# A change to a kernel

A Trainium2 kernel in Tile for eight cores. Each change is traced through the code before it is run; then its result is given, and at the end why.

## The inputs

From the reference program:

~~~python
kernel_name = 'mk_vit_tower_postln_d1_tok_img768_r4_d61e68'
~~~

The reference program's inputs, by name, type and shape, before any split over the cores:

~~~text
x: bfloat16 [64, 224, 224, 3]
L0_tok_W: bfloat16 [192, 768]
L0_tok_b: bfloat16 [192]
L0_tok_cls_token: bfloat16 [1, 1, 192]
L0_tok_pos_embed: bfloat16 [1, 197, 192]
L0_attn_w_in: bfloat16 [768, 192]
L0_attn_w_conv: bfloat16 [384, 1, 4]
L0_attn_w_xproj: bfloat16 [33, 384]
L0_attn_w_dt: bfloat16 [384, 1]
L0_attn_b_dt: bfloat16 [384]
L0_attn_a_log: bfloat16 [384, 16]
L0_attn_d_param: bfloat16 [384]
L0_attn_w_out: bfloat16 [192, 384]
L0_ffn_W_qkv: bfloat16 [576, 192]
L0_ffn_b_qkv: bfloat16 [576]
L0_ffn_W_gate: bfloat16 [8, 192]
L0_ffn_b_gate: bfloat16 [8]
L0_ffn_A: bfloat16 [8, 16, 192]
L0_ffn_B_lora: bfloat16 [8, 576, 16]
L0_ffn_W_proj: bfloat16 [192, 192]
L0_ffn_b_proj: bfloat16 [192]
~~~

## The kernel

This version passes the check below. Parts that the changes do not touch are left out, as marked.

~~~python
from concourse import mybir
BF = mybir.dt.bfloat16
F32 = mybir.dt.float32
F16 = mybir.dt.float16
F32R = mybir.dt.float32r
AL = mybir.AluOpType
AF = mybir.ActivationFunctionType
AX = mybir.AxisListType
NIMG = 8
T = 197
TP = 198
KA, KB = 116, 82
SHIFT = 24.0
LO, HI = 1e-30, 1e24
QS = (0, 98)
KW = (98, 99)
def input_shard_spec():
    return {"x": (("core_a", "core_b", "hbm"), None, None, None)}
def kernel(tc, ins, outs):
    nc = tc.nc
    out = outs[0]
    mm, tr = nc.tensor.matmul, nc.tensor.transpose
    V, S, G = nc.vector, nc.scalar, nc.gpsimd
    from contextlib import ExitStack
    with ExitStack() as st:
        cp = st.enter_context(tc.sbuf_pool(name="cp", bufs=1))
        wk = st.enter_context(tc.sbuf_pool(name="wk", bufs=2))
        w4 = st.enter_context(tc.sbuf_pool(name="w4", bufs=4))
        pu = st.enter_context(tc.psum_pool(name="pu", bufs=2))
        py = st.enter_context(tc.psum_pool(name="py", bufs=1))
# ... lines 31 to 33 left out
        def psf(p, n):
            t = pm.tile([128, 512], F32, name="mm", tag="mm")
            return t[:p, :n]
        def psb(p, n):
            t = pm.tile([128, 1024], BF, name="mb", tag="mm")
            return t[:p, :n]
        def psh(p, n):
            t = pm.tile([128, 1024], F16, name="mh", tag="mm")
            return t[:p, :n]
        x = ins["x"]
        xts = {}
        def load_x(b):
            for h in range(2):
                eng = nc.scalar if (b, h) == (1, 0) else nc.sync
                t = wk.tile([98, 768], BF, name="xt", tag="xt", bufs=4)
                src = x[b, h * 112:(h + 1) * 112, :, :].rearrange("(i r) (j w) c -> i j r (w c)", r=16, w=16)
                for i in range(7):
                    eng.dma_start(out=t[i * 14:(i + 1) * 14, :].rearrange("p (r q) -> p r q", r=16), in_=src[i])
                xts[b, h] = t
        wtok = ld.tile([96, 2, 768], BF, name="wtok")
        nc.scalar.dma_start(out=wtok[:], in_=ins["L0_tok_W"].rearrange("(m p) k -> p m k", p=96))
        load_x(0)
        load_x(1)
        pos = ld.tile([99, 2, 192], BF, name="pos")
        for h in range(2):
            nc.gpsimd.dma_start(out=pos[:, h, :], in_=ins["L0_tok_pos_embed"][0, QS[h]:QS[h] + 99, :])
        tokb = ld.tile([96, 2], BF, name="tokb")
        nc.gpsimd.dma_start(out=tokb[:], in_=ins["L0_tok_b"].rearrange("(m p) -> p m", p=96))
        clsT = ld.tile([96, 2], BF, name="clsT")
        nc.gpsimd.dma_start(out=clsT[:], in_=ins["L0_tok_cls_token"][0, 0, :].rearrange("(m p) -> p m", p=96))
        win = ld.tile([128, 6, 192], BF, name="win")
        nc.sync.dma_start(out=win[:], in_=ins["L0_attn_w_in"].rearrange("(j p) k -> p j k", p=128))
        wcv = ld.tile([128, 3, 4], BF, name="wcv")
        nc.gpsimd.dma_start(out=wcv[:], in_=ins["L0_attn_w_conv"].rearrange("(j p) o k -> p j (o k)", p=128))
        wxp = ld.tile([33, 384], BF, name="wxp")
        nc.gpsimd.dma_start(out=wxp[:], in_=ins["L0_attn_w_xproj"][:, :])
        wdtb = ld.tile([128, 3], BF, name="wdtb")
        nc.gpsimd.dma_start(out=wdtb[:], in_=ins["L0_attn_w_dt"].rearrange("(j p) o -> p (j o)", p=128))
        bdt = cp.tile([128, 3], BF, name="bdt")
        nc.gpsimd.dma_start(out=bdt[:], in_=ins["L0_attn_b_dt"].rearrange("(j p) -> p j", p=128))
        alog = ld.tile([128, 3, 16], BF, name="alog")
        nc.gpsimd.dma_start(out=alog[:], in_=ins["L0_attn_a_log"].rearrange("(j p) n -> p j n", p=128))
        dpar = ld.tile([128, 3], BF, name="dpar")
        nc.gpsimd.dma_start(out=dpar[:], in_=ins["L0_attn_d_param"].rearrange("(j p) -> p j", p=128))
        wout = ld.tile([96, 2, 384], BF, name="wout")
        nc.sync.dma_start(out=wout[:], in_=ins["L0_attn_w_out"].rearrange("(m p) k -> p m k", p=96))
        wqkv = ld.tile([96, 6, 192], BF, name="wqkv")
        nc.sync.dma_start(out=wqkv[:], in_=ins["L0_ffn_W_qkv"].rearrange("(m p) k -> p m k", p=96))
        wg = ld.tile([8, 192], BF, name="wg")
        nc.sync.dma_start(out=wg[:], in_=ins["L0_ffn_W_gate"][:, :])
        la = ld.tile([128, 192], BF, name="la")
        nc.sync.dma_start(out=la[:], in_=ins["L0_ffn_A"].rearrange("n r d -> (n r) d"))
        lb = ld.tile([96, 6, 8, 16], BF, name="lb")
        for j in range(6):
            nc.sync.dma_start(out=lb[:, j], in_=ins["L0_ffn_B_lora"][:, j * 96:(j + 1) * 96, :].rearrange("n p r -> p n r"))
        wpj = ld.tile([96, 2, 192], BF, name="wpj")
        nc.sync.dma_start(out=wpj[:], in_=ins["L0_ffn_W_proj"].rearrange("(m p) k -> p m k", p=96))
        ones = ld.tile([128, 128], BF, name="ones")
        V.memset(ones[:], 1.0)
        ident = cp.tile([128, 128], BF, name="ident")
        G.affine_select(out=ident[:], in_=ones[:], pattern=[[-1, 128]], compare_op=AL.is_equal, fill=0.0, base=0, channel_multiplier=1)
        identf = cp.tile([128, 128], F32, name="identf")
        V.tensor_copy(identf[:], ident[:])
        identh = cp.tile([128, 128], F16, name="identh")
        V.tensor_copy(identh[:], ident[:])
        identr = cp.tile([128, 128], F32R, name="identr")
        V.tensor_copy(identr[:], ident[:])
        identc = cp.tile([128, 96], BF, name="identc")
        V.memset(identc[96:128], 0.0)
        V.tensor_copy(identc[:96], ident[:96, :96])
        mhalf = cp.tile([128, 2], F32, name="mhalf")
        V.memset(mhalf[:], -0.5)
        onesf = cp.tile([99, 1], F32, name="onesf")
        V.memset(onesf[:], 1.0)
        sht = cp.tile([128, 1], F32, name="sht")
        V.memset(sht[:], -SHIFT)
        wtr = ld.tile([96, 2, 768], BF, name="wtr")
        for m in range(2):
            eng = V if m == 0 else G
            eng.tensor_copy(wtr[:, m].rearrange("p (q c) -> p c q", c=3), wtok[:, m].rearrange("p (c q) -> p c q", c=3))
        wtT = cp.tile([128, 6, 192], BF, name="wtT")
        for g in range(2):
            ps = psb(128, 576)
            for kk in range(3):
                for m in range(2):
                    k = g * 3 + kk
                    tr(ps[:, kk * 192 + m * 96: kk * 192 + m * 96 + 96], wtr[:, m, k * 128:(k + 1) * 128], ident[:96, :96])
            S.copy(wtT[:, g * 3:(g + 1) * 3, :].rearrange("p a b -> p (a b)"), ps)
        posT = cp.tile([96, 2, T], F32, name="posT")
        ps = psb(96, 400).rearrange("p (m t) -> p m t", m=2)
        for m in range(2):
            for h in range(2):
                tr(ps[:, m, QS[h]:QS[h] + KW[h]], pos[:KW[h], h, m * 96:(m + 1) * 96], ident[:KW[h], :KW[h]])
        tokbf = cp.tile([96, 2], F32, name="tokbf")
        V.tensor_copy(tokbf[:], tokb[:])
        for m in range(2):
            V.tensor_scalar(posT[:, m, 1:], ps[:, m, 1:T], tokbf[:, m:m + 1], None, op0=AL.add)
            V.tensor_tensor(posT[:, m, 0:1], ps[:, m, 0:1], clsT[:, m:m + 1], op=AL.add)
        wcvf = ld.tile([128, 3, 4], F32, name="wcvf")
        V.tensor_copy(wcvf[:], wcv[:])
        dgC = cp.tile([128, 3, 4, 128], F32R, name="dgC")
        for j in range(3):
            for k in range(4):
                G.tensor_scalar(dgC[:, j, k, :], ident[:], wcvf[:, j, k:k + 1], 0.5, op0=AL.mult, op1=AL.mult)
        wiT = cp.tile([128, 2, 768], BF, name="wiT")
        V.memset(wiT[96:128], 0.0)
        for m in range(2):
            ps = psb(96, 768)
            for j in range(6):
                tr(ps[:, j * 128:(j + 1) * 128], win[:, j, m * 96:(m + 1) * 96], ident[:])
            S.copy(wiT[:96, m, 0:384], ps[:, 0:384])
            S.mul(wiT[:96, m, 384:768], ps[:, 384:768], 0.5)
        wdt = cp.tile([128, 3], F32, name="wdt")
        V.tensor_copy(wdt[:], wdtb[:])
        onesh = cp.tile([33, 128], F16, name="onesh")
        V.memset(onesh[:], 1.0)
        wxf = cp.tile([128, 3, 80], F32R, name="wxf")
        V.tensor_scalar(wxf[:], ones[:, 0:80].unsqueeze(1).to_broadcast([128, 3, 80]), 0.0, None, op0=AL.mult)
        ps = psb(128, 108).rearrange("p (j k) -> p j k", j=3)
        for j in range(3):
            tr(ps[:, j, :33], wxp[:, j * 128:(j + 1) * 128], ident[:33, :33])
        V.tensor_copy(wxf[:, :, 32:33], ps[:, :, 0:1])
        V.tensor_copy(wxf[:, :, 0:16], ps[:, :, 1:17])
        V.tensor_copy(wxf[:, :, 64:80], ps[:, :, 17:33])
        amat = cp.tile([128, 3, 16], F32, name="amat")
        S.activation(amat[:], alog[:], AF.Exp)
        V.tensor_scalar(amat[:], amat[:], -1.0, None, op0=AL.mult)
        dparf = cp.tile([128, 3], F32, name="dparf")
        V.tensor_copy(dparf[:], dpar[:])
        dgD = cp.tile([128, 3, 128], F32R, name="dgD")
        for j in range(3):
            V.tensor_scalar(dgD[:, j, :], ident[:], dparf[:, j:j + 1], None, op0=AL.mult)
        xT = [cp.tile([128, 6, 2, T], BF, name=f"xT{p}") for p in range(1)]
        ab = [cp.tile([128, 2, 4, TP], F32, name=f"ab{p}") for p in range(3)]
        h1T = [cp.tile([128, 2, T], F16, name=f"h1T{p}") for p in range(3)]
        for t in xT:
            G.memset(t[:, :, :, 0:1], 0.0)
        for t in ab:
            G.memset(t[:, :, :, 0:1], 0.0)
        for t in h1T:
            G.memset(t[96:128], 0.0)
            G.memset(t[96:97], 1.0)
        hhs = [cp.tile([128, 2, 2, TP], BF, name=f"hh{p}") for p in range(3)]
        hls = [cp.tile([128, 2, 2, TP], BF, name=f"hl{p}") for p in range(3)]
# ... lines 178 to 180 left out
        x0r = [cp.tile([128, 2, 4 + TP], F32R, name=f"x0r{p}") for p in range(2)]
        for t in x0r:
            V.tensor_scalar(t[:, :, 0:4], ones[:, 0:8].rearrange("p (a b) -> p a b", a=2), 0.0, None, op0=AL.mult)
        Mp = [[cp.tile([128, 16, k], F16, name=f"M{p}{k}") for k in (KA, KB)] for p in range(4)]
        dTp = [cp.tile([128, 4, 384], F16, name=f"dT{p}") for p in range(2)]
# ... lines 186 to 191 left out
        W = {}
        woT = cp.tile([128, 3, 192], F32R, name="woT")
        wq = cp.tile([128, 2, 2, 12, 32], BF, name="wq")
        wv = cp.tile([128, 2, 12, 17], BF, name="wv")
        blq = cp.tile([128, 2, 12, 32], BF, name="blq")
        blv = cp.tile([128, 12, 17], BF, name="blv")
        wga = cp.tile([128, 2, 136], BF, name="wga")
        wpT = cp.tile([96, 2, 192], BF, name="wpT")
        rI = cp.tile([128, 192], BF, name="rI")
# ... lines 201 to 208 left out
        PE, ACT, DVE, POOL = range(4)
        free_at = [0.0] * 4
        ends = {}
        banks = [0.0] * 3
        LAT = 130.0
        WIN = 50.0
        def B(eng, cost, after=None, al=0, fr=0, tag=None, lag=0.0):
            return (eng, cost, after, al, fr, tag, lag)
        class Stream:
            def __lt__(self, o):
                return False
            def __init__(self, gen, bonus=0.0):
                self.gen, self.bonus, self.prev, self.held = gen, bonus, (0.0, -1), 0
                self.spec = next(gen)
# ... lines 223 to 243 left out
            def go(self, t):
                eng, cost, after, al, fr, tag, lag = self.spec
                if al:
                    banks.remove(min(banks))
                end = t + cost
                free_at[eng] = end
                self.prev = (end, eng)
                if fr:
                    banks.append(end)
                if tag is not None:
                    ends[tag] = (end + lag, eng)
                self.spec = next(self.gen, None)
        def schedule(streams):
            while streams:
                ready = [(q.start(), q) for q in streams]
                ready = [(t, q) for t, q in ready if t is not None]
                t0, q0 = min(ready, key=lambda v: v[0])
                best = max((q.bonus, -t, q) for t, q in ready if t <= t0 + WIN and q.spec[0] == q0.spec[0])
                best = (0, -best[1], best[2])
                best[2].go(best[1])
                streams = [q for q in streams if q.spec is not None]
        def late_setup():
# ... lines 266 to 295 left out
            nc.sync.dma_start(out=wga[96:97, 1, 0:8], in_=ins["L0_ffn_b_gate"].rearrange("(o n) -> o n", o=1))
            ps = psb(96, 272).rearrange("p (m k) -> p m k", m=2)
            for m in range(2):
                tr(ps[:, m, 0:8], wg[:, m * 96:(m + 1) * 96], ident[:8, :8])
                tr(ps[:, m, 8:136], la[:, m * 96:(m + 1) * 96], ident[:])
            S.copy(wga[:96], ps)
            yield B(ACT, 900, al=1, fr=1)
            ps = psb(96, 384).rearrange("p (m k) -> p m k", m=2)
            for m in range(2):
                for j in range(2):
                    tr(ps[:, m, j * 96:(j + 1) * 96], wpj[:, j, m * 96:(m + 1) * 96], ident[:96, :96])
            S.copy(wpT[:], ps)
            nc.sync.dma_start(out=rI[96:97, :], in_=ins["L0_ffn_b_proj"].rearrange("(o n) -> o n", o=1))
            yield B(ACT, 900, al=1, fr=1)
        def fl(ap):
            return ap.rearrange("p b t -> p (b t)")
        def front(p, r):
            first = [("U", 24 * (p - 1))] if p > 0 else []
            if p > 2:
                first.append(("op", 2 * (p - 3) + 1))
            for bb in range(2):
                for h in range(2):
                    xt = xts[2 * p + bb, h]
                    yield B(PE, 300, after=first, al=1)
                    ps = psb(128, 588).rearrange("p (k t) -> p k t", k=6)
                    for k in range(6):
                        tr(ps[:, k, :], xt[:, k * 128:(k + 1) * 128], ident[:98, :98])
                    yield B(ACT, 541, fr=1)
                    S.copy(xT[0][:, :, bb, 1 + h * 98:1 + h * 98 + 98], ps)
            if p < 3:
                load_x(2 * p + 2)
                load_x(2 * p + 3)
            hh, hl = hhs[p % 3], hls[p % 3]
            r.update(hh=hh, hl=hl)
            hf, pss = [], []
            for m in range(2):
                yield B(PE, 1020, al=1)
                ps = psf(96, 394)
                for k in range(6):
                    mm(ps, wtT[:, k, m * 96:(m + 1) * 96], xT[0][:, k].rearrange("p b t -> p (b t)"), start=(k == 0), stop=(k == 5))
                yield B(DVE, 480, fr=1, tag=("hf", p, m))
                f = wk.tile([96, 2, T], F32, name="hf", tag="th", bufs=2)
                V.tensor_tensor(f[:], ps.rearrange("p (b t) -> p b t", b=2), posT[:, m:m + 1, :].to_broadcast([96, 2, T]), op=AL.add)
                yield B(ACT, 422)
                S.copy(hh[:96, m, :, 0:T], f[:])
                yield B(POOL, 883, tag=("hh", p))
                G.tensor_tensor(hl[:96, m, :, 0:T], f[:], hh[:96, m, :, 0:T], op=AL.subtract)
            yield from mamba_in(p, r)
        def inproj(r, c):
            ps = psf(128, 2 * TP)
            i = 0
            for t in (r["hh"], r["hl"]):
                for m in range(2):
                    mm(ps, wiT[:, m, c * 128:(c + 1) * 128], fl(t[:, m]), start=(i == 0), stop=(i == 3))
                    i += 1
            return ps
        def zgate(p, r):
            r["zs"] = [None] * 3
            for j in range(3):
                yield B(PE, 670, after=[None, ("U", 24 * p)] + ([("yz", p - 1, j)] if p > 0 else []), al=1)
                ps = inproj(r, 3 + j)
                yield B(ACT, 381)
                th = wk.tile([128, 2 * TP], F32, name="tz", tag="tz", bufs=1)
                S.activation(th[:], ps, AF.Tanh)
                yield B(DVE, 480, fr=1, tag=("zs", p, j))
                zs = wk.tile([128, 2, TP], F32, name="zs", tag="zs", bufs=3)
                V.scalar_tensor_tensor(fl(zs[:]), th[:], 1.0, ps, op0=AL.add, op1=AL.mult)
                r["zs"][j] = zs
        def mamba_in(p, r):
            xs, pi, pc, th = ([None] * 3 for _ in range(4))
            def xin(j):
                pi[j] = inproj(r, j)
            def xev(j):
                S.copy(x0r[j % 2][:, :, 4:], pi[j].rearrange("p (b t) -> p b t", b=2))
            def conv(j):
                pc[j] = psf(128, 2 * TP)
                for k in range(4):
                    mm(pc[j], dgC[:, j, k, :], x0r[j % 2][:, :, 1 + k:1 + k + TP], start=(k == 0), stop=(k == 3))
            def tanh(j):
                th[j] = wk.tile([128, 2 * TP], F32, name="th", tag="th", bufs=2)
                S.activation(th[j][:], pc[j], AF.Tanh)
            def gate(j):
                xs[j] = wk.tile([128, 2, TP], F32R, name="xs", tag="xs", bufs=5)
                V.scalar_tensor_tensor(fl(xs[j][:]), th[j][:], 1.0, pc[j], op0=AL.add, op1=AL.mult)
            def b(what, j, dep):
                f, eng, cost, al, fr = dict(xin=(xin, PE, 670, 1, 0), xev=(xev, ACT, 381, 0, 1), conv=(conv, PE, 670, 1, 0),
                                            tanh=(tanh, ACT, 381, 0, 0), gate=(gate, DVE, 480, 0, 1))[what]
                return f, B(eng, cost, after=[dep], al=al, fr=fr, tag=(what, p, j))
            for what, j, dep in (("xin", 0, ("hh", p)), ("xev", 0, ("xin", p, 0)), ("xin", 1, ("hh", p)), ("conv", 0, ("xev", p, 0)),
                                 ("xev", 1, ("xin", p, 1)), ("tanh", 0, ("conv", p, 0)), ("conv", 1, ("xev", p, 1)), ("gate", 0, ("tanh", p, 0)),
                                 ("xin", 2, ("hh", p)), ("tanh", 1, ("conv", p, 1)), ("xev", 2, ("xin", p, 2)), ("gate", 1, ("tanh", p, 1)),
                                 ("conv", 2, ("xev", p, 2)), ("tanh", 2, ("conv", p, 2)), ("gate", 2, ("tanh", p, 2))):
                f, spec = b(what, j, dep)
                yield spec
                f(j)
            yield B(PE, 510, al=1)
            ps = psf(80, 2 * TP)
            for j in range(3):
                mm(ps, wxf[:, j, :], fl(xs[j][:]), start=(j == 0), stop=(j == 2))
            yield B(ACT, 381, fr=1, tag=("cbc", p), lag=6000.0)
            pj = wk.tile([80, 2, TP], F16, name="pj", tag="pj", bufs=1)
            S.copy(fl(pj[:]), ps)
            scr = nc.dram_tensor(f"cscr{p}", [2, 16, TP], F16)
            nc.sync.dma_start(out=scr[:, :, :].rearrange("b n t -> n b t"), in_=pj[64:80])
            cbcs = []
            for bb in range(2):
                cbc = wk.tile([128, 16, TP], F16, name="cbc", tag="cbc", bufs=4)
                nc.sync.dma_start(out=cbc[:].rearrange("p n t -> p (n t)"),
                                  in_=scr[bb:bb + 1].rearrange("o n t -> o (n t)").to_broadcast([128, 16 * TP]))
                cbcs.append(cbc)
            yield B(PE, 200, al=1)
            bps = psh(KA, 64).rearrange("p (i b n) -> p i b n", n=16, b=2)
            bT = wk.tile([KA, 2, 2, 16], F16, name="bT", tag="bT")
            for bb in range(2):
                tr(bps[:, 0, bb, :], pj[0:16, bb, 0:KA], identh[:16, :16])
                tr(bps[:KB, 1, bb, :], pj[0:16, bb, KA:TP], identh[:16, :16])
            yield B(DVE, 160, fr=1, tag=("bT", p))
            V.tensor_copy(bT[:, 0], bps[:, 0])
            V.tensor_copy(bT[:KB, 1], bps[:KB, 1])
            r["bT"] = bT
            yield B(PE, 170, al=1)
            ps = psf(128, 2 * TP)
            mm(ps, onesh[32:33, :], fl(pj[32:33]), start=True, stop=True)
            yield B(ACT, 4100, after=[None] + ([("exp", 12 * (p - 1) + 7)] if p > 0 else []), fr=1)
            dt = [wk.tile([128, 2, TP], F32, name="dt", tag="dt", bufs=4) for _ in range(3)]
            for j in range(3):
                S.activation(fl(dt[j][:]), ps, AF.Softplus, scale=wdt[:, j:j + 1], bias=bdt[:, j:j + 1])
            r["dt"] = dt
            yield B(DVE, 1450)
            dtx = wk.tile([128, 3, 2, TP], F16, name="dtx", tag="dtx", bufs=1)
            for j in range(3):
                V.tensor_tensor(fl(dtx[:, j]), fl(dt[j][:]), fl(xs[j][:]), op=AL.mult)
            dT = dTp[p % 2]
            for bb in range(2):
                for i, (o, k) in enumerate(((0, KA), (KA, KB))):
                    yield B(PE, 200, al=1)
                    ps = psh(k, 384)
                    for j in range(3):
                        tr(ps[:, j * 128:(j + 1) * 128], dtx[:, j, bb, o:o + k], identh[:])
                    yield B(ACT, 371, fr=1, tag=("dT", p, bb, i))
                    S.copy(dT[:k, 2 * bb + i, :], ps)
            r.update(xs=xs, cbc=cbcs, dT=dT)
        def diags(p, r):
            r["M"] = [[None] * 2 for _ in range(2)]
            for bb in range(2):
                for i, k in enumerate((KA, KB)):
                    yield B(POOL, 1800 if i == 0 else 1330, after=[None, ("bT", p)], tag=("M", p, bb, i))
                    bT = r["bT"]
                    Mt = Mp[(2 * p + bb) % 4][i]
                    G.affine_select(out=Mt[:k], in_=bT[:k, i, bb].unsqueeze(2).to_broadcast([k, 16, k]),
                                    pattern=[[0, 16], [-1, k]], compare_op=AL.is_equal, fill=0.0, base=0, channel_multiplier=1)
                    r["M"][bb][i] = Mt
        N = 96
        def dec(g):
            p, q = divmod(g, 24)
            j, q = divmod(q, 8)
            return p, j, q // 2, q % 2
        ub, hb, yb = {}, {}, {}
        def exps():
            for k in range(N // 2):
                p, j, nq, _ = dec(2 * k)
                for n in range(4):
                    yield B(ACT, 515, after=[None, ("dT", p, 0, 0)] + ([("scan", 2 * (k - 3) + 1)] if k > 2 else []), tag=("exp", k) if n == 3 else None)
                    S.activation(ab[k % 3][:, :, n, 1:], res[p]["dt"][j][:, :, 1:], AF.Exp, scale=amat[:, j, 4 * nq + n:4 * nq + n + 1])
        def us():
            for g in range(N):
                p, j, nq, bb = dec(g)
                yield B(PE, 400, after=[("dT", p, 1, 1), ("M", p, bb, 1)] + ([("scan", g - 2)] if g > 1 else []), tag=("U", g))
                r = res[p]
                u = pu.tile([128, 1024], F32, name="u")
                MA, MB = r["M"][bb]
                la_ = r["dT"][:, bb * 2, j * 128:(j + 1) * 128]
                lb_ = r["dT"][:, bb * 2 + 1, j * 128:(j + 1) * 128]
                n0 = nq * 4
                uv = u[:, 0:4 * TP].rearrange("p (s t) -> p s t", t=TP)
                mm(uv[:, 0:3, 0:KA], la_, MA[:, n0:n0 + 3, :], start=True, stop=True)
                mm(uv[:, 3, 0:KA], la_, MA[:, n0 + 3, :], start=True, stop=True)
                mm(uv[:, 0:2, KA:], lb_, MB[:, n0:n0 + 2, :], start=True, stop=True)
                mm(uv[:, 2:4, KA:], lb_, MB[:, n0 + 2:n0 + 4, :], start=True, stop=True)
                ub[g] = u
        def scans():
            for g in range(N):
                yield B(DVE, 1700, after=[None, ("U", g), ("exp", g // 2)] + ([("Y", g - 4)] if g > 3 else []), tag=("scan", g))
                H = w4.tile([128, 4, TP], F32R, name="H", bufs=4)
                V.tensor_tensor_scan(H[:].rearrange("p s t -> p (s t)"), ab[(g // 2) % 3][:, g % 2].rearrange("p s t -> p (s t)"),
                                     ub.pop(g)[:, 0:4 * TP], 0.0, op0=AL.mult, op1=AL.add)
                hb[g] = H
        def mults():
            for g in range(N):
                p, j, nq, bb = dec(g)
                yield B(POOL, 1640, after=[None, ("scan", g), ("cbc", p)], tag=("mult", g))
                H = hb[g]
                G.tensor_tensor(H[:], H[:], res[p]["cbc"][bb][:, 4 * nq:4 * nq + 4, :], op=AL.mult)
        def ys():
            for g in range(N):
                p, j, nq, bb = dec(g)
                new = nq == 0 and bb == 0
                last = nq == 3 and bb == 1
                yield B(PE, 430 + 170 * new, after=[None, ("mult", g)], tag=("Y", g))
                H = hb.pop(g)
                if new:
                    yps = py.tile([128, 512], F32, name="yps")
                    mm(yps[:, :2 * TP], dgD[:, j, :], fl(res[p]["xs"][j][:]), start=True, stop=False)
                for s in range(4):
                    mm(yps[:, bb * TP:(bb + 1) * TP], identr[:], H[:, s, :], start=False, stop=(last and s == 3))
                if last:
                    yield B(DVE, 480, after=[None, ("zs", p, j)] + ([("op", 2 * p - 1), ("op", 2 * p - 2)] if p > 0 and j == 0 else []), tag=("yz", p, j))
                    if j == 0:
                        res[p]["yz"] = wk.tile([128, 3, 2, TP], F32R, name="yz", tag="yz", bufs=1)
                    V.tensor_tensor(fl(res[p]["yz"][:, j]), yps[:, :2 * TP], fl(res[p]["zs"][j][:]), op=AL.mult)
        def lnorm(ps, dst, box):
            yield B(ACT, 371, fr=1)
            hs = at.tile([99, 2, 192], F32, name="hs", tag="hs")
            dst = hs if dst is None else dst
            box.append(hs)
            S.copy(hs[:], ps)
            yield B(DVE, 900)
            stt = w4.tile([99, 2, 6], F32, name="stt")
            mv = w4.tile([99, 2, 2], F32, name="mv")
            rs = w4.tile([99, 2], F32, name="rs")
            for h in range(2):
                V.bn_stats(stt[:, h, :], hs[:, h, :])
            for h in range(2):
                V.bn_aggr(mv[:, h, :], stt[:, h, :])
            yield B(POOL, 950)
            G.tensor_scalar(rs[:], mv[:, :, 1], 1e-5, None, op0=AL.add)
            G.tensor_tensor(rs[:], rs[:], mhalf[:99], op=AL.pow)
            yield B(DVE, 580)
            for h in range(2):
                V.tensor_scalar(dst[:, h, :], hs[:, h, :], mv[:, h, 0:1], rs[:, h:h + 1], op0=AL.subtract, op1=AL.mult)
        def transp(src, dt_, idn):
            t = pm.tile([128, 512 if dt_ == F32 else 1024], dt_, name="mt", tag="mm")
            ps = t[:96, :400].rearrange("p (m t) -> p m t", m=2)
            for m in range(2):
                for h in range(2):
                    tr(ps[:, m, QS[h]:QS[h] + KW[h]], src[:KW[h], h, m * 96:(m + 1) * 96], idn[:KW[h], :KW[h]])
            return ps[:, :, :T]
        last = [None]
        def attn(b):
            nonlocal at
            p, bb = divmod(b, 2)
            yield B(PE, 1700, after=[("yz", p, 2), "setup"] + ([("sent", b - 2)] if b > 1 else []), al=1, tag=("op", b))
            if at is None:
                ld_cm.__exit__(None, None, None)
                at = st.enter_context(tc.sbuf_pool(name="at", bufs=2, reuse_waits="tile"))
            r = res[p]
            yz = r["yz"]
            ps = psf(99, 384).rearrange("p (h e) -> p h e", h=2)
            for h in range(2):
                for j in range(3):
                    mm(ps[:, h, :], yz[:, j, bb, QS[h]:QS[h] + 99], W["woT"][:, j, :], start=(j == 0), stop=False)
                for m in range(2):
                    for i, t in enumerate((r["hh"], r["hl"])):
                        mm(ps[:, h, m * 96:(m + 1) * 96], t[:, m, bb, QS[h]:QS[h] + 99], ident[:, :96], start=False, stop=(m == 1 and i == 1))
            box = []
            yield from lnorm(ps, None, box)
# ... lines 552 to 558 left out
            hL = at.tile([96, 2, T], F16, name="hL", tag="hL")
# ... lines 560 to 568 left out
            gl = at.tile([99, 2, 136], F32, name="gl", tag="gl")
            S.copy(gl[:], ps)
            yield B(DVE, 370)
            mx = w4.tile([99, 2, 8], F32, name="mx")
            for h in range(2):
                V.max(mx[:, h, :], gl[:, h, 0:8])
            ex = w4.tile([99, 2, 8], F32, name="ex")
# ... lines 576 to 579 left out
            sm = w4.tile([99, 2, 1], F32, name="sm")
            mk = w4.tile([99, 2, 8], F32, name="mk")
# ... lines 582 to 586 left out
            ad = at.tile([99, 2, 128], F16, name="ad", tag="ad")
# ... lines 588 to 595 left out
            adT = at.tile([128, T], F16, name="adT", tag="adT")
# ... lines 597 to 604 left out
            v = at.tile([99, 2, 12, 17], F16, name="v", tag="v")
            S.copy(v[:].rearrange("p h a c -> p h (a c)"), ps)
            qk = at.tile([128, 3, 2, T], F16, name="qk", tag="qk")
            on = at.tile([99, 2, 12, 16], F16, name="on", tag="on")
            for g in range(3):
# ... lines 610 to 617 left out
                P = w4.tile([99, 4, 2, T], BF, name="P", bufs=3)
# ... lines 619 to 626 left out
                O = pm.tile([128, 512], F32, name="O", tag="mm")
# ... lines 628 to 641 left out
            oT = at.tile([96, 2, T], F16, name="oT", tag="oT")
# ... lines 643 to 650 left out
            mine = at.tile([99, 386], BF, name="mine", tag="mine")
            if b == 7:
                cl = at.tile([99, 192], F32, name="cl", tag="gl")
                ok = w4.tile([99, 1], F32, name="ok", tag="ok", bufs=1)
# ... lines 655 to 664 left out
        def send(b, mine):
            every = at.tile([99, 8, 386], BF, name="every", tag="every", bufs=1)
# ... lines 667 to 677 left out
        def flat(t):
            t = t[:]
            return t.rearrange({3: "p a b -> p (a b)", 4: "p a b c -> p (a b c)"}[len(t.shape)])
        def redo(b):
            qk = at.tile([128, 3, 2, T], F16, name="qk", tag="qk")
            v = at.tile([99, 2, 12, 17], F16, name="v", tag="v")
            hT1 = h1T[b % 3]
            on = at.tile([99, 2, 12, 16], F16, name="on", tag="on")
            for t, d in zip((qk, v, hT1), saved[b]):
                nc.sync.dma_start(out=flat(t), in_=d[:, :])
            for g in range(3):
                P = w4.tile([99, 4, 2, T], BF, name="P", bufs=3)
                for jj in range(4):
# ... lines 691 to 693 left out
                    m = w4.tile([99, 2], F32, name="m", tag="rs")
                    V.reduce_max(m[:], ps, axis=AX.X)
                    V.tensor_scalar(m[:], m[:], -0.25, None, op0=AL.mult)
                    pq = at.tile([99, 2, T], F16, name="pq", tag="hL")
# ... lines 698 to 704 left out
                O = pm.tile([128, 512], F32, name="O", tag="mm")
# ... lines 706 to 714 left out
            oT = at.tile([96, 2, T], F16, name="oT", tag="oT")
# ... lines 716 to 722 left out
            mine = at.tile([99, 386], BF, name="mine", tag="mine")
# ... lines 724 to 728 left out
        at = None
        rls = cp.tile([99, 8, 3, 2, 4], F32, name="rls")
        saved = [[nc.dram_tensor(f"sv{i}_{b}", [r, n], F16) for i, (r, n) in enumerate(((128, 1182), (99, 408), (128, 394)))] for b in range(8)]
        res = [dict() for _ in range(4)]
        def setup():
            yield from late_setup()
            ends["setup"] = (free_at[ACT], ACT)
        def chain(f):
            for p in range(4):
                yield from f(p, res[p])
        ET = mybir.EngineType
# ... lines 740 to 743 left out
        good = w4.tile([99, 8], F32, name="good", tag="good", bufs=1)
# ... lines 745 to 747 left out
        tot = w4.tile([1, 2], F32, name="tot", tag="tot", bufs=1)
        V.reduce_sum(tot[:, 0:1], gs, axis=AX.X)
        V.tensor_scalar(tot[:, 1:2], tot[:, 0:1], 99.0 * 192 * 8, None, op0=AL.is_equal)
        flag = w4.tile([1, 1], mybir.dt.int32, name="flag", tag="flag", bufs=1)
# ... lines 752 to 757 left out
~~~

## The check

Each version is built for the chip and then run in the instruction-level simulator with its race detector on. The run must end, and the outputs must be finite and agree with the reference within bounds. A version can fail by a data race, a semaphore race, a deadlock, NaN or inf, wrong values, a read of memory that it has not written, or a refusal by the build. The simulator fills memory that was never written with NaN and refuses most reads of bytes that still belong to an earlier tile. Tile gives a tile its slot at its first write; tiles of one tag take their slots in the order in which the code first writes them, while other ready work may be reordered; a deadlock over slots is found when the kernel is built.

## Change 1, to the kernel above

~~~diff
--- before.py
+++ after.py
@@ -53,7 +53,6 @@
         wtok = ld.tile([96, 2, 768], BF, name="wtok")
         nc.scalar.dma_start(out=wtok[:], in_=ins["L0_tok_W"].rearrange("(m p) k -> p m k", p=96))
         load_x(0)
-        load_x(1)
         pos = ld.tile([99, 2, 192], BF, name="pos")
         for h in range(2):
             nc.gpsimd.dma_start(out=pos[:, h, :], in_=ins["L0_tok_pos_embed"][0, QS[h]:QS[h] + 99, :])
@@ -63,6 +62,7 @@
         nc.gpsimd.dma_start(out=clsT[:], in_=ins["L0_tok_cls_token"][0, 0, :].rearrange("(m p) -> p m", p=96))
         win = ld.tile([128, 6, 192], BF, name="win")
         nc.sync.dma_start(out=win[:], in_=ins["L0_attn_w_in"].rearrange("(j p) k -> p j k", p=128))
+        load_x(1)
         wcv = ld.tile([128, 3, 4], BF, name="wcv")
         nc.gpsimd.dma_start(out=wcv[:], in_=ins["L0_attn_w_conv"].rearrange("(j p) o k -> p j (o k)", p=128))
         wxp = ld.tile([33, 384], BF, name="wxp")
@@ -109,8 +109,7 @@
         V.memset(sht[:], -SHIFT)
         wtr = ld.tile([96, 2, 768], BF, name="wtr")
         for m in range(2):
-            eng = V if m == 0 else G
-            eng.tensor_copy(wtr[:, m].rearrange("p (q c) -> p c q", c=3), wtok[:, m].rearrange("p (c q) -> p c q", c=3))
+            (V.tensor_copy if m == 0 else S.copy)(wtr[:, m].rearrange("p (q c) -> p c q", c=3), wtok[:, m].rearrange("p (c q) -> p c q", c=3))
         wtT = cp.tile([128, 6, 192], BF, name="wtT")
         for g in range(2):
             ps = psb(128, 576)
@@ -137,24 +136,12 @@
                 G.tensor_scalar(dgC[:, j, k, :], ident[:], wcvf[:, j, k:k + 1], 0.5, op0=AL.mult, op1=AL.mult)
         wiT = cp.tile([128, 2, 768], BF, name="wiT")
         V.memset(wiT[96:128], 0.0)
-        for m in range(2):
-            ps = psb(96, 768)
-            for j in range(6):
-                tr(ps[:, j * 128:(j + 1) * 128], win[:, j, m * 96:(m + 1) * 96], ident[:])
-            S.copy(wiT[:96, m, 0:384], ps[:, 0:384])
-            S.mul(wiT[:96, m, 384:768], ps[:, 384:768], 0.5)
         wdt = cp.tile([128, 3], F32, name="wdt")
         V.tensor_copy(wdt[:], wdtb[:])
         onesh = cp.tile([33, 128], F16, name="onesh")
         V.memset(onesh[:], 1.0)
         wxf = cp.tile([128, 3, 80], F32R, name="wxf")
         V.tensor_scalar(wxf[:], ones[:, 0:80].unsqueeze(1).to_broadcast([128, 3, 80]), 0.0, None, op0=AL.mult)
-        ps = psb(128, 108).rearrange("p (j k) -> p j k", j=3)
-        for j in range(3):
-            tr(ps[:, j, :33], wxp[:, j * 128:(j + 1) * 128], ident[:33, :33])
-        V.tensor_copy(wxf[:, :, 32:33], ps[:, :, 0:1])
-        V.tensor_copy(wxf[:, :, 0:16], ps[:, :, 1:17])
-        V.tensor_copy(wxf[:, :, 64:80], ps[:, :, 17:33])
         amat = cp.tile([128, 3, 16], F32, name="amat")
         S.activation(amat[:], alog[:], AF.Exp)
         V.tensor_scalar(amat[:], amat[:], -1.0, None, op0=AL.mult)
@@ -309,37 +296,58 @@
             yield B(ACT, 900, al=1, fr=1)
         def fl(ap):
             return ap.rearrange("p b t -> p (b t)")
+        def in_weights():
+            for m in range(2):
+                ps = psb(96, 768)
+                for j in range(6):
+                    tr(ps[:, j * 128:(j + 1) * 128], win[:, j, m * 96:(m + 1) * 96], ident[:])
+                S.copy(wiT[:96, m, 0:384], ps[:, 0:384])
+                S.mul(wiT[:96, m, 384:768], ps[:, 384:768], 0.5)
+            ps = psb(128, 108).rearrange("p (j k) -> p j k", j=3)
+            for j in range(3):
+                tr(ps[:, j, :33], wxp[:, j * 128:(j + 1) * 128], ident[:33, :33])
+            V.tensor_copy(wxf[:, :, 32:33], ps[:, :, 0:1])
+            V.tensor_copy(wxf[:, :, 0:16], ps[:, :, 1:17])
+            V.tensor_copy(wxf[:, :, 64:80], ps[:, :, 17:33])
         def front(p, r):
             first = [("U", 24 * (p - 1))] if p > 0 else []
             if p > 2:
                 first.append(("op", 2 * (p - 3) + 1))
-            for bb in range(2):
-                for h in range(2):
-                    xt = xts[2 * p + bb, h]
-                    yield B(PE, 300, after=first, al=1)
-                    ps = psb(128, 588).rearrange("p (k t) -> p k t", k=6)
-                    for k in range(6):
-                        tr(ps[:, k, :], xt[:, k * 128:(k + 1) * 128], ident[:98, :98])
-                    yield B(ACT, 541, fr=1)
-                    S.copy(xT[0][:, :, bb, 1 + h * 98:1 + h * 98 + 98], ps)
-            if p < 3:
-                load_x(2 * p + 2)
-                load_x(2 * p + 3)
+            pt, pe, hf = [None] * 4, [None] * 2, [None] * 2
             hh, hl = hhs[p % 3], hls[p % 3]
+            def xtr(i):
+                xt = xts[2 * p + i // 2, i % 2]
+                pt[i] = psb(128, 588).rearrange("p (k t) -> p k t", k=6)
+                for k in range(6):
+                    tr(pt[i][:, k, :], xt[:, k * 128:(k + 1) * 128], ident[:98, :98])
+            def xcp(i):
+                S.copy(xT[0][:, :, i // 2, 1 + i % 2 * 98:99 + i % 2 * 98], pt[i])
+            def emb(m):
+                pe[m] = psf(96, 394)
+                for k in range(6):
+                    mm(pe[m], wtT[:, k, m * 96:(m + 1) * 96], xT[0][:, k].rearrange("p b t -> p (b t)"), start=(k == 0), stop=(k == 5))
+            def hadd(m):
+                hf[m] = wk.tile([96, 2, T], F32, name="hf", tag="th", bufs=2)
+                V.tensor_tensor(hf[m][:], pe[m].rearrange("p (b t) -> p b t", b=2), posT[:, m:m + 1, :].to_broadcast([96, 2, T]), op=AL.add)
+            def hhi(m):
+                S.copy(hh[:96, m, :, 0:T], hf[m][:])
+            def hlo(m):
+                G.tensor_tensor(hl[:96, m, :, 0:T], hf[m][:], hh[:96, m, :, 0:T], op=AL.subtract)
+            kinds = dict(xtr=(xtr, PE, 300, 1, 0), xcp=(xcp, ACT, 541, 0, 1), emb=(emb, PE, 1100, 1, 0), hadd=(hadd, DVE, 480, 0, 1),
+                         hhi=(hhi, ACT, 422, 0, 0), hlo=(hlo, POOL, 883, 0, 0))
+            for what, i, dep in (("xtr", 0, None), ("xtr", 1, None), ("xcp", 0, "xtr"), ("xtr", 2, None), ("xcp", 1, "xtr"), ("xtr", 3, None),
+                                 ("xcp", 2, "xtr"), ("xcp", 3, "xtr"), ("emb", 0, "xcp3"), ("emb", 1, "xcp3"), ("hadd", 0, "emb"), ("hadd", 1, "emb"),
+                                 ("hhi", 0, "hadd"), ("hhi", 1, "hadd"), ("hlo", 0, "hhi"), ("hlo", 1, "hhi")):
+                f, eng, cost, al, fr = kinds[what]
+                after = first if dep is None else [(dep[:3], p, 3)] if dep == "xcp3" else [(dep, p, i)]
+                yield B(eng, cost, after=after, al=al, fr=fr, tag=("hh", p) if what == "hlo" else (what, p, i))
+                f(i)
+                if p == 0 and (what, i) == ("emb", 1):
+                    in_weights()
+                if p < 3 and (what, i) == ("xtr", 3):
+                    load_x(2 * p + 2)
+                    load_x(2 * p + 3)
             r.update(hh=hh, hl=hl)
-            hf, pss = [], []
-            for m in range(2):
-                yield B(PE, 1020, al=1)
-                ps = psf(96, 394)
-                for k in range(6):
-                    mm(ps, wtT[:, k, m * 96:(m + 1) * 96], xT[0][:, k].rearrange("p b t -> p (b t)"), start=(k == 0), stop=(k == 5))
-                yield B(DVE, 480, fr=1, tag=("hf", p, m))
-                f = wk.tile([96, 2, T], F32, name="hf", tag="th", bufs=2)
-                V.tensor_tensor(f[:], ps.rearrange("p (b t) -> p b t", b=2), posT[:, m:m + 1, :].to_broadcast([96, 2, T]), op=AL.add)
-                yield B(ACT, 422)
-                S.copy(hh[:96, m, :, 0:T], f[:])
-                yield B(POOL, 883, tag=("hh", p))
-                G.tensor_tensor(hl[:96, m, :, 0:T], f[:], hh[:96, m, :, 0:T], op=AL.subtract)
             yield from mamba_in(p, r)
         def inproj(r, c):
             ps = psf(128, 2 * TP)
@@ -352,7 +360,7 @@
         def zgate(p, r):
             r["zs"] = [None] * 3
             for j in range(3):
-                yield B(PE, 670, after=[None, ("U", 24 * p)] + ([("yz", p - 1, j)] if p > 0 else []), al=1)
+                yield B(PE, 670, after=[None, ("U", 24 * p)] + ([("yz", p - 1, j, 1)] if p > 0 else []), al=1)
                 ps = inproj(r, 3 + j)
                 yield B(ACT, 381)
                 th = wk.tile([128, 2 * TP], F32, name="tz", tag="tz", bufs=1)
@@ -380,7 +388,8 @@
             def b(what, j, dep):
                 f, eng, cost, al, fr = dict(xin=(xin, PE, 670, 1, 0), xev=(xev, ACT, 381, 0, 1), conv=(conv, PE, 670, 1, 0),
                                             tanh=(tanh, ACT, 381, 0, 0), gate=(gate, DVE, 480, 0, 1))[what]
-                return f, B(eng, cost, after=[dep], al=al, fr=fr, tag=(what, p, j))
+                extra = [("Y", 24 * (p - 1))] if what == "gate" and j == 2 and p > 0 else []
+                return f, B(eng, cost, after=[dep] + extra, al=al, fr=fr, tag=(what, p, j))
             for what, j, dep in (("xin", 0, ("hh", p)), ("xev", 0, ("xin", p, 0)), ("xin", 1, ("hh", p)), ("conv", 0, ("xev", p, 0)),
                                  ("xev", 1, ("xin", p, 1)), ("tanh", 0, ("conv", p, 0)), ("conv", 1, ("xev", p, 1)), ("gate", 0, ("tanh", p, 0)),
                                  ("xin", 2, ("hh", p)), ("tanh", 1, ("conv", p, 1)), ("xev", 2, ("xin", p, 2)), ("gate", 1, ("tanh", p, 1)),
@@ -416,24 +425,27 @@
             yield B(PE, 170, al=1)
             ps = psf(128, 2 * TP)
             mm(ps, onesh[32:33, :], fl(pj[32:33]), start=True, stop=True)
-            yield B(ACT, 4100, after=[None] + ([("exp", 12 * (p - 1) + 7)] if p > 0 else []), fr=1)
+            yield B(ACT, 4100, after=[None] + ([("exp", 24 * (p - 1) + 15)] if p > 0 else []), fr=1)
             dt = [wk.tile([128, 2, TP], F32, name="dt", tag="dt", bufs=4) for _ in range(3)]
             for j in range(3):
                 S.activation(fl(dt[j][:]), ps, AF.Softplus, scale=wdt[:, j:j + 1], bias=bdt[:, j:j + 1])
             r["dt"] = dt
-            yield B(DVE, 1450)
+            yield B(DVE, 1450, tag=("dtx", p))
             dtx = wk.tile([128, 3, 2, TP], F16, name="dtx", tag="dtx", bufs=1)
             for j in range(3):
                 V.tensor_tensor(fl(dtx[:, j]), fl(dt[j][:]), fl(xs[j][:]), op=AL.mult)
             dT = dTp[p % 2]
-            for bb in range(2):
-                for i, (o, k) in enumerate(((0, KA), (KA, KB))):
-                    yield B(PE, 200, al=1)
-                    ps = psh(k, 384)
+            pd = [None] * 4
+            for what, i in (("tr", 0), ("tr", 1), ("cp", 0), ("tr", 2), ("cp", 1), ("tr", 3), ("cp", 2), ("cp", 3)):
+                o, k = ((0, KA), (KA, KB))[i % 2]
+                if what == "tr":
+                    yield B(PE, 250, after=[("dtx", p)], al=1, tag=("dtr", p, i))
+                    pd[i] = psh(k, 384)
                     for j in range(3):
-                        tr(ps[:, j * 128:(j + 1) * 128], dtx[:, j, bb, o:o + k], identh[:])
-                    yield B(ACT, 371, fr=1, tag=("dT", p, bb, i))
-                    S.copy(dT[:k, 2 * bb + i, :], ps)
+                        tr(pd[i][:, j * 128:(j + 1) * 128], dtx[:, j, i // 2, o:o + k], identh[:])
+                else:
+                    yield B(ACT, 371, after=[("dtr", p, i)], fr=1, tag=("dT", p, i // 2, i % 2))
+                    S.copy(dT[:k, i, :], pd[i])
             r.update(xs=xs, cbc=cbcs, dT=dT)
         def diags(p, r):
             r["M"] = [[None] * 2 for _ in range(2)]
@@ -448,19 +460,32 @@
         N = 96
         def dec(g):
             p, q = divmod(g, 24)
+            if p == 3:
+                bb, q = divmod(q, 12)
+                return p, q // 4, q % 4, bb
             j, q = divmod(q, 8)
             return p, j, q // 2, q % 2
         ub, hb, yb = {}, {}, {}
         def exps():
             for k in range(N // 2):
-                p, j, nq, _ = dec(2 * k)
-                for n in range(4):
-                    yield B(ACT, 515, after=[None, ("dT", p, 0, 0)] + ([("scan", 2 * (k - 3) + 1)] if k > 2 else []), tag=("exp", k) if n == 3 else None)
-                    S.activation(ab[k % 3][:, :, n, 1:], res[p]["dt"][j][:, :, 1:], AF.Exp, scale=amat[:, j, 4 * nq + n:4 * nq + n + 1])
+                a = ab[k % 3]
+                wait = [("scan", 2 * (k - 3) + 1)] if k > 2 else []
+                for w in range(2 if k >= 36 else 1):
+                    p, j, nq, bb = dec(2 * k + w)
+                    for n in range(4):
+                        scale = amat[:, j, 4 * nq + n:4 * nq + n + 1]
+                        tag = ("exp", 2 * k + w) if n == 3 else None
+                        yield B(ACT, 515 if p < 3 else 351, after=[None, ("dT", p, 0, 0)] + wait, tag=tag)
+                        if p < 3:
+                            S.activation(a[:, :, n, 1:], res[p]["dt"][j][:, :, 1:], AF.Exp, scale=scale)
+                            if n == 3:
+                                ends["exp", 2 * k + 1] = (free_at[ACT] , ACT)
+                        else:
+                            S.activation(a[:, w, n, 1:], res[p]["dt"][j][:, bb, 1:], AF.Exp, scale=scale)
         def us():
             for g in range(N):
                 p, j, nq, bb = dec(g)
-                yield B(PE, 400, after=[("dT", p, 1, 1), ("M", p, bb, 1)] + ([("scan", g - 2)] if g > 1 else []), tag=("U", g))
+                yield B(PE, 460, after=[("dT", p, 1, 1), ("M", p, bb, 1)] + ([("scan", g - 2)] if g > 1 else []), tag=("U", g))
                 r = res[p]
                 u = pu.tile([128, 1024], F32, name="u")
                 MA, MB = r["M"][bb]
@@ -475,7 +500,7 @@
                 ub[g] = u
         def scans():
             for g in range(N):
-                yield B(DVE, 1700, after=[None, ("U", g), ("exp", g // 2)] + ([("Y", g - 4)] if g > 3 else []), tag=("scan", g))
+                yield B(DVE, 1700, after=[None, ("U", g), ("exp", g)] + ([("Y", g - 4)] if g > 3 else []), tag=("scan", g))
                 H = w4.tile([128, 4, TP], F32R, name="H", bufs=4)
                 V.tensor_tensor_scan(H[:].rearrange("p s t -> p (s t)"), ab[(g // 2) % 3][:, g % 2].rearrange("p s t -> p (s t)"),
                                      ub.pop(g)[:, 0:4 * TP], 0.0, op0=AL.mult, op1=AL.add)
@@ -489,20 +514,24 @@
         def ys():
             for g in range(N):
                 p, j, nq, bb = dec(g)
-                new = nq == 0 and bb == 0
-                last = nq == 3 and bb == 1
-                yield B(PE, 430 + 170 * new, after=[None, ("mult", g)], tag=("Y", g))
+                whole = p < 3
+                new = nq == 0 and (bb == 0 or not whole)
+                end = nq == 3 and (bb == 1 or not whole)
+                yield B(PE, 600 + 200 * new, after=[None, ("mult", g)], tag=("Y", g))
                 H = hb.pop(g)
+                part = slice(0, 2) if whole else slice(bb, bb + 1)
                 if new:
                     yps = py.tile([128, 512], F32, name="yps")
-                    mm(yps[:, :2 * TP], dgD[:, j, :], fl(res[p]["xs"][j][:]), start=True, stop=False)
+                    yv = yps[:, :2 * TP].rearrange("p (b t) -> p b t", b=2)
+                    mm(yv[:, part], dgD[:, j, :], res[p]["xs"][j][:, part], start=True, stop=False)
                 for s in range(4):
-                    mm(yps[:, bb * TP:(bb + 1) * TP], identr[:], H[:, s, :], start=False, stop=(last and s == 3))
-                if last:
-                    yield B(DVE, 480, after=[None, ("zs", p, j)] + ([("op", 2 * p - 1), ("op", 2 * p - 2)] if p > 0 and j == 0 else []), tag=("yz", p, j))
-                    if j == 0:
+                    mm(yv[:, bb], identr[:], H[:, s, :], start=False, stop=(end and s == 3))
+                if end:
+                    fst = p > 0 and j == 0 and (whole or bb == 0)
+                    yield B(DVE, 480 if whole else 270, after=[None, ("zs", p, j)] + ([("op", 2 * p - 1), ("op", 2 * p - 2)] if fst else []), tag=("yz", p, j, bb))
+                    if j == 0 and (whole or bb == 0):
                         res[p]["yz"] = wk.tile([128, 3, 2, TP], F32R, name="yz", tag="yz", bufs=1)
-                    V.tensor_tensor(fl(res[p]["yz"][:, j]), yps[:, :2 * TP], fl(res[p]["zs"][j][:]), op=AL.mult)
+                    V.tensor_tensor(res[p]["yz"][:, j, part], yv[:, part], res[p]["zs"][j][:, part], op=AL.mult)
         def lnorm(ps, dst, box):
             yield B(ACT, 371, fr=1)
             hs = at.tile([99, 2, 192], F32, name="hs", tag="hs")
@@ -534,7 +563,7 @@
         def attn(b):
             nonlocal at
             p, bb = divmod(b, 2)
-            yield B(PE, 1700, after=[("yz", p, 2), "setup"] + ([("sent", b - 2)] if b > 1 else []), al=1, tag=("op", b))
+            yield B(PE, 1700, after=[("yz", p, 2, 1 if p < 3 else bb), "setup"] + ([("sent", b - 2)] if b > 1 else []), al=1, tag=("op", b))
             if at is None:
                 ld_cm.__exit__(None, None, None)
                 at = st.enter_context(tc.sbuf_pool(name="at", bufs=2, reuse_waits="tile"))
~~~

### Trace

1. Hunks in order.
   - `load_x(1)` moves behind the `win` DMA (tag `xt`, 4 slots).
   - The second `wtr` copy goes from G to S.
   - The `wiT` and `wxf` fills move into `in_weights`, called from `front(0)` (tag `mm`).
   - `front` becomes an interleaved table (`pt`, `pe`, `hf`; tags `mm`, `th`).
   - `zgate` and `attn` wait on four-part `yz` keys.
   - `gate` 2 gains a wait on `("Y", 24*(p-1))`.
   - The `dt` wait becomes `24*(p-1)+15`.
   - The `dT` transposes are interleaved.
   - `dec` reorders p=3, image by image.
   - `exps` splits the p=3 work by half of `ab`.
   - `scans` waits on `("exp", g)`.
   - `ys` treats p=3 per image (`yps`, `yz`, `zs`).

2. `load_x` and `xt`. Images 0 and 1 give four tiles for four slots. The next four come from `load_x(2)` and `load_x(3)`, emitted after `xtr` 3, so all four `xtr` readers of the old tiles are already in the code. `load_x(1)` still precedes `front`. No slot waits for an unissued reader.

3. `S.copy` on `wtr`: SBUF to SBUF, bf16, 96 partitions, three-dimensional patterns. The Trainium skill lists a plain copy among ScalarE's operations, and ScalarE may read and write SBUF. It writes the same half `m=1` that G wrote.

4. `in_weights`: who writes `wiT` before it is read? The first reader is `inproj` through `xin` 0 in `mamba_in(0, r)`, reached by `yield from` after the whole table of `front(0)`. The call sits after `emb` 1. `zgate(0)` waits on `("U", 0)`, later still. The zero fills `V.memset(wiT[96:128], 0.0)` and the zero `V.tensor_scalar(wxf[:], ...)` remain ahead. `win` and `wxp` are in `ld`, closed only in `attn`, after `yz`. Order holds.

5. Can the `mm` slots lock in `in_weights`? `banks = [0.0] * 3` models three. When it runs, `pe[0]` and `pe[1]` are live, with `hadd` emitted afterwards. Tile 1 takes the third slot; its `S.copy` and `S.mul` are its only readers and free it; tile 2 takes that, then the `wxf` tile. Slots come from the free pool, so none of these has to await `pe[0]`. Other streams at that moment: `exps`, `us` and `zgate` await later keys, while the printed `late_setup` steps allocate and free in one step. No cycle.

6. The `front` table. `xtr0, xtr1, xcp0, xtr2, xcp1, xtr3, xcp2, xcp3` keeps at most two `pt` tiles live. For i=3, `i // 2`=1 and the columns are 99:197, width 98, matching `pt[3]` of [128,6,98]. For i=0 they are 1:99. Together with the zeroed column 0 all 197 are covered. `emb` waits on `("xcp", p, 3)`, a key really set by `(what, p, i)`; keys `xtr`, `emb`, `hadd`, `hhi` match their producers likewise. `hf` uses both `th` slots; both `hlo` readers are emitted before the first `tanh` allocates `th`. The old key `("hf", p, m)` has no printed reader; unseen lines are not judged.

7. `gate` 2 and `xs` with 5 slots. p=0 takes three, p=1 takes two free, and its third reuses p=0's `xs[0]`, whose last reader is the `dgD` matmul at g=0 in `ys`. Waiting on `("Y", 0)` puts that reader in the code first. `pc[2]` is held meanwhile: could that starve Y? `us` and `ys` use `pu` and `py`, not `mm`, and U for that g was already emitted by `first`. Two other `mm` banks remain for `zgate`. For p=3, Y(48) frees p=2's `xs[0]` in the same way.

8. `dt`, 4 slots. p=1's third tile needs p=0's `dt[1]`, last read at k=7. The old key was 7; the new one is 15 = 2·7+1. Does that key exist? At p<3 the tag gives `("exp", 14)` and the line `ends["exp", 2 * k + 1]` gives 15, run in the same `go`. For p=3 the key is 63, k=31, p=2, also set. p=3's own `dt` tiles have no successor.

9. `dT` interleave. i=0..3 gives (bb, half) = (i//2, i%2), and `dT[:k, i, :]` equals the old `2 * bb + i`. At most two `pd` are live. `r.update(... dT=dT)` runs in the same step that sets `("dT", p, 1, 1)`, before `us` resumes. Offsets are (0,116), (116,82).

10. `dec` and `exps` at p=3. g=72: bb 0, j 0, nq 0. g=83: bb 0, j 2, nq 3. g=84: bb 1, j 0, nq 0. g=95: bb 1, j 2, nq 3. All 24 pairs occur once. k=36 is g=72,73, exactly where p=3 begins. `a[:, w, n, 1:]` is [128,197] and so is `dt[j][:, bb, 1:]`. `scans` reads `ab[(g // 2) % 3][:, g % 2]` with g=2k+w, so w matches `g % 2`; at p<3 `g % 2` is bb, as before. Column 0 stays zero. Reuse of `ab[k % 3]` waits for scan 2(k-3)+1, and Tile tracks the actual accesses. The half read is always the half written.

11. `ys` at p<3: `part` is 0:2, start covers 396 columns, `yv[:, bb]` accumulates, `end` at nq 3, bb 1. At p=3 each (bb, j) has its own `yps`: start on one 198-column half, sixteen identity matmuls on the same half, stop at nq 3. The Trainium skill says `first_mm` clears the bits of the whole bank on the written quadrants; is another group open there? No: `new` allocates a fresh `yps`, and the `yz` multiply has already been emitted as the reader of the former. `yv` is reassigned with it. The multiply reads only `yv[:, part]`, so the unwritten half of the bank is never read. One PSUM input for VectorE; shapes [128,1,198] agree among `yz`, `yv`, `zs`.

12. `yz` ownership. At p=3 the tile is taken at g=75, with `fst` waiting on ops 5 and 4, the readers of p=2's tile. It is not retaken at g=87, since bb is 1. `attn(6)` waits on `("yz", 3, 2, 0)`, set at g=83, and reads only `yz[:, j, 0, ...]`, columns to 197; all three j are written for bb 0 by then. `attn(7)` waits on `("yz", 3, 2, 1)`, g=95. For p<3 the tag carries bb=1, as `zgate` and `attn` ask. Each reader follows its writers in code.

13. Other p=3 lifetimes: `zs` has three tiles in three slots, held until bb 1 is done, and no later `zgate` allocates. `xs`, `cbc`, `Mp` and `dTp` of p=3 are not recycled by a later p either.

14. Weighing: no fault appears in the printed lines. The riskiest new accesses are the half-filled `yps` and `yz` of p=3, closed by `yv[:, part]` and `"yz", p, 2, 1 if p < 3 else bb`; next is the nested allocation in `in_weights`, closed by each tile's own readers. What remains is the unseen `late_setup` and `start`. The forecast is that the version passes.

Verdict before the run: it passes the check (chance of passing: 85 in 100).

### Result

The version passed the check.

## Why change 1 passed

A near version deadlocked:

~~~text
concourse.bass_interp.DeadlockException: Deadlock detected!
Tile xs_1429 (needed by I-1430, InstTensorScalarPtr from kernel.py::387) is waiting for a slot of tag 'xs' (without tag= or offset=, a tile's tag is its name) of pool 'wk' (bufs=5); all of that tag's slots are held by xs_1365, xs_1395, xs_826, xs_836, xs_851.
If the tiles on a line above must be live at the same time, raise bufs= for their tag or give some of them another tag.
Core 0, ins I-1436, InstMatmult from kernel.py::402 deadlocked waiting for instruction I-1430, InstTensorScalarPtr from kernel.py::387 to complete in instruction I-1436
[cut]
~~~

From that version to this one:

~~~diff
--- before.py
+++ after.py
@@ -389,5 +389,6 @@
                 f, eng, cost, al, fr = dict(xin=(xin, PE, 670, 1, 0), xev=(xev, ACT, 381, 0, 1), conv=(conv, PE, 670, 1, 0),
                                             tanh=(tanh, ACT, 381, 0, 0), gate=(gate, DVE, 480, 0, 1))[what]
-                return f, B(eng, cost, after=[dep], al=al, fr=fr, tag=(what, p, j))
+                extra = [("Y", 24 * (p - 1))] if what == "gate" and j == 2 and p > 0 else []
+                return f, B(eng, cost, after=[dep] + extra, al=al, fr=fr, tag=(what, p, j))
             for what, j, dep in (("xin", 0, ("hh", p)), ("xev", 0, ("xin", p, 0)), ("xin", 1, ("hh", p)), ("conv", 0, ("xev", p, 0)),
                                  ("xev", 1, ("xin", p, 1)), ("tanh", 0, ("conv", p, 0)), ("conv", 1, ("xev", p, 1)), ("gate", 0, ("tanh", p, 0)),
~~~

The near version broke at tag `xs`, `bufs=5`. Pass 0 takes three tiles, and pass 1 has two free slots. Its third tile, for `gate` 2, must reuse the first tile of pass 0. That tile's last reader is the matmul `mm(yv[:, part], dgD[:, j, :], res[p]["xs"][j][:, part], ...)` at g=0.

The near version lacks `extra`, so nothing makes the scheduler emit `gate` 2 after Y(0). Its message shows that: `xs_1429` waits while five tiles hold the slots. These are likely three of pass 0 (`xs_826`, `xs_836`, `xs_851`) and two of pass 1 (`xs_1365`, `xs_1395`). Matmul I-1436 then waits for I-1430, which needs the new tile. The message does not name the freeing matmul. The added lines put it, and its like in later passes, ahead of `gate` 2, and with them the version passes; with five tiles still holding the slots in the near version, it likely stood behind there.

With `extra = [("Y", 24 * (p - 1))]`, `gate` 2 becomes ready only once Y(0) is recorded. `go` runs `next(self.gen, None)` in the same call, so the freeing matmul is already in the code.

The earlier kernel had no such wait either; only the modelled costs and the slower serial `front` likely kept the order (no run isolates it).

The message shows the rule at work: with all of its tag's slots held, a tile waits for a slot, in this kernel until a holder's readers are done. The build finds the cycle, so no program results.

The trace in hindsight. The forecast was right. Step 7 decided it: it counted three plus two tiles against 5 slots, named the `dgD` matmul at g=0 as last reader and closed the reuse with Y(0).

Step 7 closed pass 3 "in the same way"; the first two gates of pass 2 rest on something else. They need Y(8) and Y(16), and `("U", 24)` needs scan 22, which needs Y(18), so both are emitted.

Step 5 rested on left-out lines: the declaration of `pm` is not printed, and `banks = [0.0] * 3` stood in for its size. The pass settles that doubt at the build, and step 14's, over the unseen `late_setup` and `start` lines, as far as the check goes; the chip is not run.

To carry over. When a change reorders or speeds up a software-scheduled producer of a rotating tag, count the tiles against `bufs` and find, for each reused slot, the printed wait that puts the old tile's last reader into the code before the new tile's first write.
